# A change to a kernel

A Trainium2 kernel in raw Bass. Each change is traced through the code before it is run; then its result is given, and at the end why.

## The inputs

From the reference program:

~~~python
kernel_name = 'mk_early_fusion_d1_tok_img256_r4_c775e1'
~~~

The reference program's inputs, by name, type and shape:

~~~text
x: float32 [16, 1, 96, 96]
txt: float32 [16, 128, 64]
L0_tok_conv_w: float32 [4, 1, 2, 2]
L0_tok_conv_b: float32 [4]
L0_tok_wq: float32 [64, 64]
L0_tok_bq: float32 [64]
L0_tok_wk: float32 [64, 64]
L0_tok_bk: float32 [64]
L0_tok_wv: float32 [64, 64]
L0_tok_bv: float32 [64]
L0_tok_wo: float32 [64, 64]
L0_tok_bo: float32 [64]
L0_attn_base_phases: float32 [2048, 64]
L0_attn_Wk1: float32 [64, 64]
L0_attn_bk1: float32 [64]
L0_attn_Wk2: float32 [64, 32]
L0_attn_bk2: float32 [32]
L0_attn_Wq1: float32 [64, 64]
L0_attn_bq1: float32 [64]
L0_attn_Wq2: float32 [64, 32]
L0_attn_bq2: float32 [32]
L0_attn_Wvc: float32 [64, 64]
L0_attn_bvc: float32 [64]
L0_attn_Wvp: float32 [64, 64]
L0_attn_bvp: float32 [64]
L0_attn_Wg1: float32 [64, 16]
L0_attn_bg1: float32 [16]
L0_attn_Wg2: float32 [16, 2]
L0_attn_bg2: float32 [2]
L0_attn_ln_g: float32 [64]
L0_attn_ln_b: float32 [64]
L0_attn_Wo: float32 [64, 64]
L0_attn_bo: float32 [64]
L0_ffn_Wg: float32 [64, 8]
L0_ffn_bg: float32 [8]
L0_ffn_W1: float32 [8, 64, 256]
L0_ffn_b1: float32 [8, 256]
L0_ffn_W2: float32 [8, 256, 64]
L0_ffn_b2: float32 [8, 64]
~~~

## The kernel

This version passes the check below. Parts that the changes do not touch are left out, as marked.

~~~python
from contextlib import ExitStack
import numpy as np
import concourse.bass as bass
from concourse import mybir
F32 = mybir.dt.float32
F32R = mybir.dt.float32r
ACT = mybir.ActivationFunctionType
ALU = mybir.AluOpType
AX = mybir.AxisListType
B, IMG, D, TXT = 16, 96, 64, 128
CH = 4
PATCH = (IMG // 2) ** 2 // D
SI = CH * PATCH
SC = SI // 2
L = SI + TXT
NP = B // 2
COLS = NP * L
NWIN = COLS // 128
GW = [3, 4, 4, 4, 2]
NG = len(GW)
# ... lines 21 to 26 stand in the diff
MEND = MOFF[2] + L - 256
TAIL = L - 256
EPS = 1e-5
WARM_UP = 6
CONV = [(0, 2), (2, 4), (4, 8)]
CONV_SET = [0, 0, 1, 1, 2, 2, 2, 2]
LAST_PAIR = [(GC[g] + 128 * GW[g] - 1) // L for g in range(NG)]
# ... lines 34 to 37 left out
ROUND = 1.5 * 2.0 ** 23
PI32 = 3.1415925
COL = {}
# ... lines 41 to 43 left out
    COL[_name] = (sum(n for _, n in COL.values()), _n)
# ... lines 45 to 53 left out
BANKS = {
    "qkv": [(0, 1)] * NP, "scores": [(2 + 2 * (b % 2),) for b in range(NP)], "mix": [(7,)] * NP,
    "tok_out": [(6,)] * NP, "hidden": [(2,)] * NP, "values": [(0,)] * NP, "content": [(1,)] * NP,
    "phases": [(4,)] * NP, "memory": [(2 + 2 * (b % 2),) for b in range(NP)], "recall": [(1,)] * NP,
# ... lines 58 to 64 stand in the diff
PAIR_AT = {
    "qkv": (0, 0), "scores": (1, 1), "exps": (1, 4.7), "probs_n": (2, 0.5), "probs_t": (2, 4.5),
    "mix": (3, 3), "tok_out": (4, 4), "hidden": (9, 8), "phases": (10, 7.5), "phase_abs": (11, 0.4),
# ... lines 68 to 75 left out
FIRST_AT = {
# ... lines 77 to 80 left out
LATER_AT = {
# ... lines 82 to 85 left out
EXPERT_AT = {
# ... lines 87 to 91 left out
EXPERTS = 28
LN1_SHIFT = [0, 0, 0, 0, 0]
SHIFT = [0, 1, 1, 1, 1]
def make_plan():
    plan = []
# ... lines 97 to 100 left out
    plan += [(0.5 + t // 2, 0.01, "taps", t) for t in range(6)]
    for b in range(NP):
        plan += [(slot + b, order, stage, b) for stage, (slot, order) in PAIR_AT.items()]
# ... lines 104 to 116 stand in the diff
                 w2_d, b2_d, sel_d, out):
    with ExitStack() as ctx:
        def sb(name, shape, dt=F32):
            return ctx.enter_context(nc.sbuf_tensor(name, shape, dt))
        def sem(name):
            return ctx.enter_context(nc.semaphore(name))
# ... lines 123 to 126 left out
        ident = sb("ident", [128, 128])
# ... lines 128 to 133 left out
        w1 = sb("w1", [128, E * HID])
        w2 = sb("w2", [128, 16, 64])
        b2 = sb("b2", [16, 128])
        minus_half = sb("minus_half", [128, 8])
        phase = sb("phase", [128, 2, L])
        turns = sb("turns", [128, L])
        turn_p = sb("turn_p", [128, 2, L])
        turn_n = sb("turn_n", [128, 2, L])
        arena = sb("arena", [128, 4, 1024])
        flat = arena[:, :, :].rearrange("p a b -> p (a b)")
# ... lines 144 to 165 stand in the diff
        xn = sb("xn", [128, 2, 512])
        xn2 = sb("xn2", [128, 2, 512])
        xt = sb("xt", [128, COLS])
# ... lines 169 to 176 left out
        wo_c = sb("wo_c", [128, 128])
        bo_b = sb("bo_b", [128, 64])
        shift = sb("shift", [128, 2])
        hid = sb("hid", [128, 2, 2, L])
        trig = sb("trig", [128, 2, COLS])
        vc = sb("vc", [128, NP, 384])
        cons = trig[:, 0, :]
        ones = sb("ones", [128, 2 * L])
# ... lines 185 to 194 left out
        lg = sb("lg", [128, 8, 8])
        eq = sb("eq", [128, 8, 8])
        k1 = sb("k1", [128, 2, 8, 8])
        k2 = sb("k2", [128, 2, 8, 8])
        top = sb("top", [128, 4, 8])
# ... lines 200 to 210 stand in the diff
                                          "txt", "ident", "mask", "w1", "w2", "b2", "diag")}
        S = {n: sem(n) for n in (
# ... lines 213 to 215 left out
            "zeros", "hid_mm", "hid_sb", "vp_mm", "vp_used", "vc_mm", "vc_sb", "ph_mm", "ph_sb",
            "ph_abs", "trig_sb", "cum_sb", "pos_sb", "reduced", "base_abs", "base_trig", "base_n", "consts",
# ... lines 218 to 230 stand in the diff
            return pix[:, v, tap, PATCH * (lo - 4 * v):PATCH * (hi - 4 * v)].rearrange("p (b s) -> p b s", s=PATCH)
        def col(name, i=0, lo=0, hi=128):
            c = COL[name][0] + i
            return cols[lo:hi, c:c + 1]
# ... lines 235 to 242 left out
        def blocks(ap, width=64):
            return ap.rearrange("p (k d) -> p k d", d=width)
        def spread(ap, n, width=64):
            return ap.unsqueeze(2).to_broadcast([128, n, width])
        def over(ap, n):
            return ap.unsqueeze(1).to_broadcast([128, n, ap.shape[-1]])
        def nb(g):
            return 2 * GW[g]
        def cut(g):
            return slice(GC[g], GC[g] + 128 * GW[g])
        def added(g, e):
            return (E - 1) * g + e
        def xt_steps(g):
            return [range(w, min(w + 2, GW[g])) for w in range(0, GW[g], 2)]
        XT_DONE = [sum(len(xt_steps(k)) for k in range(g + 1)) for g in range(NG)]
# ... lines 258 to 260 left out
        def _(sp):
# ... lines 262 to 268 left out
            for h in range(2):
# ... lines 270 to 273 left out
                sp.dma_start(gate_w[r, h, :], spl_cols("gate")[r, :]).then_inc(ld["diag"], 16)
            sp.dma_start(attw[:, :], attw_d).then_inc(ld["attw"], 16)
            sp.dma_start(mask[:, 0:MOFF[2]], const_d[:, 128:128 + MOFF[2]]).then_inc(ld["mask"], 16)
            sp.dma_start(mask[128 - TAIL:128, MOFF[2]:MEND], const_d[0:TAIL, 128 + MOFF[2]:128 + MEND])\
                .then_inc(ld["mask"], 16)
            sp.dma_start(mask[0:128 - TAIL, MOFF[2]:MEND], const_d[TAIL:128, 128 + MOFF[2]:128 + MEND])\
                .then_inc(ld["mask"], 16)
# ... lines 281 to 303 stand in the diff
                        sp.dma_start(dst.rearrange("(w p) d -> p w d", p=128), src).then_inc(S["stored"], 16)
            sp.wait_ge(S["stored"], 16 * 2 * NG)
        @block.gpsimd
        def _(pool):
            steps = [0]
            def link(ins):
                steps[0] += 1
                ins.then_inc(S["pchain"], 1)
                pool.wait_ge(S["pchain"], steps[0])
            link(pool.memset(ones[:, :], 1.0))
            pool.memset(ones[:, L:L + 1], 0.0).then_inc(S["consts"], 1)
            link(pool.memset(minus_half[:, :], -0.5))
            link(pool.memset(vc_w[:, :, :], 0.0))
# ... lines 317 to 327 stand in the diff
                                   minus_half[:, 0:nb(g)], ALU.pow).then_inc(rstd_ok[kind], 1)
            for stage, i in PLAN["pool"]:
# ... lines 330 to 344 left out
                elif stage == "streams":
                    pool.wait_ge(S["cum_sb"], i + 1)
                    link(pool.tensor_tensor(cum[:, i % 2, :, :], cum[:, i % 2, :, :], turn_n[:, :, :], ALU.mult))
                    pool.tensor_tensor(h0s[:, i, :], cum[:, i % 2, 0, :], cum[:, i % 2, 1, :],
                                       ALU.add).then_inc(S["pos_sb"], 1)
                elif stage == "ln2_stats":
# ... lines 351 to 363 stand in the diff
            act.dma_start(ident[:, :], const_d[:, 0:128]).then_inc(ld["ident"], 16)
            act.dma_start(rows[:, :], rows_d).then_inc(ld["rows"], 16)
            act.dma_start(phase[:, :, :], phase_d).then_inc(ld["phase"], 16)
# ... lines 367 to 369 left out
            def first_tap(s):
                lo, hi = CONV[s]
# ... lines 372 to 376 left out
            for stage, i in PLAN["act"]:
# ... lines 378 to 475 left out
                elif stage == "route_t":
                    act.wait_ge(S["route_d"], i + 1)
                    act.activation(tl[:, i, 0:nb(i)], dl[:, i, 0:nb(i)], ACT.Tanh, scale=0.5)\
                        .then_inc(S["route_t"], 1)
                elif stage == "bias_t":
# ... lines 481 to 507 stand in the diff
            steps = [0]
            def link(ins):
                steps[0] += 1
                ins.then_inc(S["vchain"], 1)
                dve.wait_ge(S["vchain"], steps[0])
            dve.wait_ge(ld["cols"], 16)
            dve.wait_ge(ld["pix0"], 16)
            def conv_tap(s, tap):
                lo, hi = CONV[s]
# ... lines 517 to 557 left out
            def pick(n, values, one_hot, best):
                link(dve.tensor_reduce(best, values, AX.X, ALU.max))
                link(dve.tensor_tensor(eq[:, 0:n, :], values, spread(best, n, 8), ALU.is_equal))
                link(dve.tensor_tensor(eq[:, 0:n, :], eq[:, 0:n, :], over(row("rank"), n), ALU.mult))
                link(dve.tensor_reduce(top[:, 3, 0:n], eq[:, 0:n, :], AX.X, ALU.max))
                link(dve.tensor_tensor(one_hot, eq[:, 0:n, :], spread(top[:, 3, 0:n], n, 8), ALU.is_equal))
            for stage, i in PLAN["dve"]:
# ... lines 565 to 678 left out
                elif stage == "attn_out":
# ... lines 680 to 683 left out
                    dve.tensor_tensor(blocks(ns[:, i % 2, 0:n]), blocks(ps[:, bank("attn_out", i), 0:n]), spread(rstd[:, 1, i, 0:nb(i)], nb(i)),
                                      ALU.mult).then_inc(S["h1_ps"], 1)
                    dve.wait_ge(S["h1_ps"], i + 1)
                    dve.tensor_tensor(res[:, cut(i)], ns[:, i % 2, 0:n], res[:, cut(i)], ALU.add).then_inc(S["h1_sb"], 1)
                elif stage == "ln3_stats":
# ... lines 689 to 745 stand in the diff
            reader = {}
            def take(bank, read_out, count):
                if bank in reader:
                    pe.wait_ge(*reader[bank])
                reader[bank] = (S[read_out], count)
# ... lines 751 to 754 left out
            for stage, i in PLAN["pe"]:
# ... lines 756 to 817 left out
                        take(bank(stage, i, s), "xt2_sb" if second else "xt_sb", XT_DONE[i] - len(xt_steps(i)) + s + 1)
# ... lines 819 to 918 left out
                elif stage == "route":
                    pe.wait_ge(S["xt2_sb"], XT_DONE[i])
                    take(bank("route", i), "lg_sb", i + 1)
                    for w in range(GW[i]):
                        c = GC[i] + 128 * w
                        ins = pe.matmul(ps[:, bank("route", i), 16 * w:16 * w + 16], xt[:, c:c + 128], diag(gate_w),
# ... lines 925 to 932 stand in the diff
                    pe.wait_ge(S["centre"], 1)
                    pe.wait_ge(S["fold_in"], 1)
                    take(bank("fold", i), "bo_b", 1)
                    pe.matmul(ps[:, bank("fold", i), 0:128], centre[:, :], wo_g[:, :], start=True, stop=True)
                    pe.matmul(ps[:, bank("fold", i), 128:192], ln_b[:, :], attw[0:64, 128:192], start=True, stop=True)\
                        .then_inc(S["fold_mm"], 1)
                elif stage == "bias_t":
                    pe.wait_ge(ld["b2"], 16)
                    pe.wait_ge(ld["ident"], 16)
# ... lines 942 to 980 stand in the diff
def _diagonal(a):
    out = np.zeros((128, 128), np.float32)
# ... lines 983 to 985 left out
def kernel(**inputs):
# ... lines 987 to 996 left out
    col = {
# ... lines 998 to 1050 left out
~~~

## The check

Each version is built for the chip and then run in the instruction-level simulator with its race detector on. The run must end, and the outputs must be finite and agree with the reference within bounds. A version can fail by a data race, a semaphore race, a deadlock, NaN or inf, wrong values, a read of memory that it has not written, or a refusal by the build. The simulator fills memory that was never written with NaN and refuses most reads of bytes that still belong to an earlier tile. The race detector takes semaphore waits and drains, with what follows from them, as order. Queue order serves between TensorE's matmuls and transposes, except in the row-tile case below; on another engine it does not order a compute instruction's write after an earlier compute instruction's read, whatever the distance. It also counts as data races, when nothing orders them, two engines on one PSUM bank and 32-partition quadrant, reads included; two matmuls from different row tiles of one tiling mode into one bank and quadrant; and two Pool instructions in which different Q7 cores both read or both write the same 16 partitions, the cores being counted from each operand's start partition. A wait on an engine's compute instruction covers its earlier compute instructions. Most reads of SBUF or PSUM bytes last written under another tensor's name are refused, padding included.

## Change 1, to the kernel above

~~~diff
--- before.py
+++ after.py
@@ -21,6 +21,18 @@
 GC = [128 * sum(GW[:g]) for g in range(NG)]
 assert sum(GW) == NWIN
 E, HID = 8, 256
+SG = [1, 2]
+DG = [0, 3, 4]
+NS, ND = len(SG), len(DG)
+assert sorted(SG + DG) == list(range(NG)) and all(GW[g] == 4 for g in SG)
+TILE = 512
+CAP = 256 * 4 * NS
+NU = ((2 * CAP + E * (TILE - 1)) // TILE + 1) // 2
+SLOTS = E * CAP + (2 * NU - 2 * CAP // TILE) * TILE
+WROW = HID + 132
+STEPS = [("dense", e) for e in range(E)] + [("unit", u) for u in range(NU)]
+STEPS += [("dense", d) for d in range(E, E * ND)]
+STEP_OF = {name: n for n, name in enumerate(STEPS)}
 MCH = [(m, min(128, L - m)) for m in range(0, L, 128)]
 CHUNK = [(0, 0), (128, 128), (L - 128, 256)]
 MOFF = [0, L, 2 * L - 128]
@@ -58,7 +70,8 @@
     "h0_t": [(6,)] * NG, "xn_t": [(7, 6)] * NG, "mix_gate": [(6,)] * NG, "combine": [(6, 7)] * NG,
     "norm_s": [(6,)] * NG, "attn_out": [(7,)] * NG, "xn2_t": [(7, 6)] * NG, "route": [(6,)] * NG,
     "weights_t": [(6,)] * NG, "finish": [(7,)] * NG, "bias_t": [(6,)], "fold": [(7,)],
-    "expert": [(0, 2)] * (NG * E), "expert_out": [(4 + i % 2,) for i in range(NG * E)],
+    "expert": [(0, 2)] * len(STEPS), "expert_out": [(4 + i % 2,) for i in range(len(STEPS))],
+    "rank": [(6,)] * NS, "unit_t": [(7,)] * NU, "unit_b": [(6,)] * NU,
 }
 def bank(stage, i, k=0):
     return BANKS[stage][i][k]
@@ -104,13 +117,22 @@
     plan += [(slot, order, "trig", b) for b, (slot, order) in enumerate(TRIG_AT)]
     for g in range(NG):
         plan += [(slot + LAST_PAIR[g] + LN1_SHIFT[g], order, stage, g) for stage, (slot, order) in LN1_AT.items()]
-        start = EXPERTS + E * g
-        steps = FIRST_AT if g == 0 else LATER_AT
-        plan += [(slot + start + SHIFT[g], order, stage, g) for stage, (slot, order) in steps.items()]
-        for e in range(E):
-            plan += [(slot + start + e, order, stage, E * g + e) for stage, (slot, order) in EXPERT_AT.items()]
-        plan += [(start + SHIFT[g] - 2, 10.2, "wide", g), (start + E + 1, 10.7, "finish", g),
-                 (start + E + 1, 10.8, "store", g)]
+        plan += [(28 + LAST_PAIR[g] + slot / 8, order, stage, g) for stage, (slot, order) in FIRST_AT.items()
+                 if stage != "weights_t"]
+        if g in SG:
+            plan += [(28.2 + LAST_PAIR[g], 1, "rank", SG.index(g)), (28.2 + LAST_PAIR[g], 2, "scatter", SG.index(g))]
+        else:
+            plan += [(30 + LAST_PAIR[g], 11, "weights_t", g), (63 if g == DG[2] else 30 + LAST_PAIR[g], 12, "wide", g)]
+    for n, (kind, d) in enumerate(STEPS):
+        t = 45 + n
+        plan += [(t, 4, "expert", n), (t + 1, 5, "expert_out", n)]
+        if kind == "unit":
+            plan += [(t - 2, 1, "load", d), (t - 1, 1, "unit_t", d), (t + 2, 3, "unit_b", d), (t + 2, 4, "ystore", d)]
+        elif d % E == E - 1:
+            plan += [(t + 1, 6, "finish", DG[d // E]), (t + 1, 7, "store", DG[d // E])]
+    plan.append((44, 0, "tiles", 0))
+    for k in range(NS):
+        plan += [(63 + 3 * k, 1, "gather", k), (67 + 3 * k, 2, "merge", k), (67 + 3 * k, 3, "store", SG[k])]
     return [(stage, i) for _, _, stage, i in sorted(plan)]
 PLAN = {name: make_plan() for name in ("sp", "pool", "act", "dve", "pe")}
 def fusion_block(nc, x_a, x_b, cols_d, tokw_d, phase_d, rows_d, attw_d, spl_d, txt_d, const_d, w1_d,
@@ -144,22 +166,30 @@
         hidden_e = arena
         pix = flat[:, 0:1152].rearrange("p (v t b s) -> p v t (b s)", v=2, t=4, b=4)
         table = sb("table", [128, 1])
+        nought = flat[:, 2048:3072]
         centre, wo_g = flat[:, 1152:1280], flat[:, 1280:1408]
         ln_b = flat[0:64, 1408:1536]
-        featf = sb("feat", [128, NP, SI])
+        early = sb("early", [128, 5632])
+        def part(lo, *shape):
+            n = int(np.prod(shape))
+            names = "abcd"[:len(shape)]
+            sizes = {names[k]: shape[k] for k in range(1, len(shape))}
+            return early[:, lo:lo + n].rearrange(f"p ({' '.join(names)}) -> p {' '.join(names)}", **sizes)
+        featf = part(0, NP, SI)
         feat = featf[:, :, :].rearrange("p b (c s) -> p b c s", c=CH)
-        qs = sb("qs", [128, 3, SI])
-        ks = sb("ks", [128, 3, SI])
+        qs, ks = part(1152, 3, SI), part(1584, 3, SI)
         y = sb("y", [128, 2, 2, L])
         cum = sb("cum", [128, 2, 2, L])
-        vs = sb("vs", [128, 4, 256])
-        probs = sb("probs", [128, 2, 4, SI])
-        probs_t = sb("probs_t", [128, 2, 2, 2 * SI])
+        vs = part(2016, 4, 256)
+        probs, probs_t = part(3040, 2, 4, SI), part(4192, 2, 2, 2 * SI)
         mem = sb("mem", [128, 2, 2, MEND])
         negmax = sb("negmax", [128, 2, 4])
         rsum = sb("rsum", [128, 2, 4])
         rinv = sb("rinv", [128, 2, 4])
-        mixed = sb("mixed", [128, 2, SI])
+        mixed = part(5344, 2, SI)
+        xs = part(0, 3, 4, 128)
+        wu = part(1536, 3, 2, WROW)
+        xg = part(1536 + 6 * WROW, 2, TILE)
         h0s = sb("h0s", [128, NP, L])
         h0f = h0s[:, :, :].rearrange("p b l -> p (b l)")
         res = sb("res", [128, NWIN * 128])
@@ -200,11 +230,47 @@
         dl = sb("dl", [128, NG, 8])
         tl = sb("tl", [128, NG, 8])
         wsp = sb("wsp", [128, 4, 16])
+        picks = sb("picks", [128, NS, 2, 8, E])
+        chosen = sb("chosen", [128, NS, 64])
+        before = sb("before", [128, 128])
+        home = sb("home", [128, E])
+        home_2 = sb("home_2", [128, E])
+        tile_no = sb("tile_no", [128, 2 * NU])
+        keep = sb("keep", [128, E, 9])
+        upto = sb("upto", [128, NS, E, 9])
+        rank = sb("rank", [128, 8, 8])
+        at = sb("at", [128, 2, 8, 8])
+        slot = sb("slot", [128, NS, 2, 8], mybir.dt.uint32)
+        share = sb("share", [128, NS, 2, 8])
+        row_f = sb("row_f", [128, NS, 2, 8])
+        y_row = sb("y_row", [128, NS, 2, 8], mybir.dt.uint32)
+        lead = sb("lead", [128, E])
+        odds = sb("odds", [128, 2, 8])
+        gaps = sb("gaps", [128, NS, 2, 8])
+        tiles = sb("tiles", [128, E])
+        jump = sb("jump", [128, E])
+        ends = sb("ends", [128, E])
+        past = turns[:, 0:2 * NU * E].rearrange("p (t e) -> p t e", e=E)
+        moved = phase[:, 0, 0:2 * NU * E].rearrange("p (t e) -> p t e", e=E)
+        gap_of = phase[:, 1, 0:128 * NS].rearrange("p (r e) -> p r e", e=E)
+        owner = sb("owner", [128, 2 * NU])
+        moves = sb("moves", [128, 2 * NU])
+        where = sb("where", [128, NU, 4], mybir.dt.int32)
+        back = vc[:, :, :].rearrange("p b c -> p (b c)")[:, 0:1024 * NS].rearrange("p (g j c) -> p g j c", g=NS, j=2)
+        x_slots = nc.dram_tensor("x_slots", [SLOTS, 64], F32, kind="Internal").ap()
+        y_slots = nc.dram_tensor("y_slots", [2 * NU * TILE, 64], F32, kind="Internal").ap()
+        w_of = nc.dram_tensor("w_of", [E, 128, WROW], F32, kind="Internal").ap()
         wt = sb("wt", [64, 2, 128])
         scaled = sb("scaled", [128, 2, 512])
         acc = sb("acc", [128, 2, 512])
-        b2_col = sb("b2_col", [128, E])
-        wide = sb("wide", [128, 2, E, 512])
+        b2_col = sb("b2_col", [128, E, 2])
+        wide_1 = sb("wide_1", [128, E, 128 * GW[DG[1]]])
+        wide_m = sb("wide_m", [128, E * 128 * max(GW[DG[0]], GW[DG[2]])])
+        wide_0 = wide_m[:, 0:E * 128 * GW[DG[0]]].rearrange("p (e c) -> p e c", e=E)
+        wide_2 = wide_m[:, 0:E * 128 * GW[DG[2]]].rearrange("p (e c) -> p e c", e=E)
+        wide = [wide_0, wide_1, wide_2]
+        yt = wide_m[:, 0:2 * TILE].rearrange("p (n c) -> p n c", n=2)
+        ys = wide_m[:, 2 * TILE:4 * TILE].rearrange("p (n c) -> p n c", n=2)
         rows_of = [nc.dram_tensor(f"rows_of{g}", [16, 128 * GW[g]], F32, kind="Internal").ap() for g in range(NG)]
         ps = ctx.enter_context(nc.psum_tensor("ps", [128, 8, 512], F32))
         ld = {n: sem("ld_" + n) for n in ("pix0", "pix1", "pix2", "cols", "tokw", "phase", "rows", "attw", "spl",
@@ -218,13 +284,18 @@
             "mem_mm", "mem_sb", "rec_mm", "rec_sb", "comb_mm", "comb_sb", "ns_mm", "ns_sb",
             "ao_mm", "h1_ps", "h1_sb", "lg_mm", "route_d", "route_t", "route_w", "wt_mm", "wt_sb", "b2_mm", "b2_sb",
             "e1_mm", "gelu", "e2_mm", "scaled_sb", "acc_sb", "stored",
-            "tap0", "rows_out", "centre", "fold_in", "fold_mm", "wo_c", "bo_b", "shift",
+            "tap0", "rows_out", "chosen", "rk_mm", "ranks", "slots", "where", "w_of", "y_rows", "nought",
+            "clear", "ut_mm", "xg_sb", "yt_sb", "ub_mm", "ys_sb", "merged", "centre", "fold_in", "fold_mm", "wo_c", "bo_b", "shift",
             "fin_mm", "out_sb", "vchain", "pchain", "lg_sb")}
         wide_ld = [sem(f"wide_ld{q}") for q in range(E // 2)]
         var_ok = [sem(f"var{k}") for k in range(3)]
         centred = [sem(f"centred{k}") for k in range(3)]
         rstd_ok = [sem(f"rstd{k}") for k in range(3)]
         xn_ok = [sem(f"xn{k}") for k in range(3)]
+        y_st = [sem(f"y_st{k}") for k in range(2)]
+        scat = [sem(f"scat{k}") for k in range(NS)]
+        gath = [sem(f"gath{k}") for k in range(NS)]
+        unit_ld = [sem(f"unit_ld{k}") for k in range(3)]
         def pixels(s, tap):
             lo, hi = CONV[s]
             v = lo // 4
@@ -281,23 +352,64 @@
             sp.dma_start(w1[:, :], w1_d).then_inc(ld["w1"], 16)
             sp.dma_start(w2[:, :, :], w2_d).then_inc(ld["w2"], 16)
             sp.dma_start(b2[:, :], b2_d[0:16, :]).then_inc(ld["b2"], 16)
+            table_of = w_of.rearrange("e p c -> p e c")
+            b1 = COL["b1"][0]
+            sp.dma_start(table_of[:, :, 0:HID], w1_d.rearrange("p (e c) -> p e c", e=E)).then_inc(S["w_of"], 16)
+            sp.dma_start(table_of[:, :, HID:HID + 128], w2_d.rearrange("p (e c) d -> p e (c d)", e=E))\
+                .then_inc(S["w_of"], 16)
+            sp.dma_start(table_of[:, :, HID + 128:HID + 130], cols_d[:, b1:b1 + 2 * E].rearrange("p (e c) -> p e c", e=E))\
+                .then_inc(S["w_of"], 16)
+            sp.wait_ge(S["nought"], 1)
+            sp.dma_start(x_slots.rearrange("(p r) d -> p (r d)", p=128).rearrange("p (n c) -> p n c", c=1024),
+                         nought.unsqueeze(1).to_broadcast([128, SLOTS // 2048, 1024])).then_inc(S["clear"], 16)
             for stage, i in PLAN["sp"]:
-                if stage == "wide":
-                    n = 128 * GW[i]
-                    sp.wait_ge(S["wt_sb"], i + 1)
+                if stage == "bias_t":
+                    sp.wait_ge(S["b2_sb"], 1)
+                    sp.dma_start(table_of[:, :, HID + 130:HID + 132], b2_col[:, :, :]).then_inc(S["w_of"], 16)
+                elif stage == "load":
+                    if i == 0:
+                        sp.wait_ge(S["w_of"], 16 * 4)
+                        sp.wait_ge(S["tok_mm"], NP)
+                        sp.wait_ge(S["where"], 1)
+                        for k in range(NS):
+                            sp.wait_ge(scat[k], 16 * 16)
+                    if i >= 3:
+                        sp.wait_ge(S["yt_sb"], i - 2)
+                    for h in range(2):
+                        first = sp.value_load(where[0:1, i, h:h + 1], min_val=0, max_val=SLOTS - TILE)
+                        e = sp.value_load(where[0:1, i, 2 + h:3 + h], min_val=0, max_val=E - 1)
+                        sp.dma_start(xs[:, i % 3, :, 64 * h:64 * h + 64], x_slots[bass.ds(first, TILE), :]
+                                     .rearrange("(c p) d -> p c d", p=128)).then_inc(unit_ld[i % 3], 16)
+                        sp.dma_start(wu[:, i % 3, h, :], w_of[bass.ds(e, 1), :, :].rearrange("a p d -> p (a d)"))\
+                            .then_inc(unit_ld[i % 3], 16)
+                elif stage == "ystore":
+                    sp.wait_ge(S["ys_sb"], i + 1)
+                    for h in range(2):
+                        first = TILE * (2 * i + h)
+                        sp.dma_start(y_slots[first:first + TILE, :].rearrange("(c p) d -> p c d", p=128),
+                                     ys[:, i % 2, :].rearrange("p (c h d) -> p c h d", h=2, d=64)[:, :, h, :])\
+                            .then_inc(y_st[i % 2], 16)
+                elif stage == "wide":
+                    n, k = 128 * GW[i], DG.index(i)
+                    sp.wait_ge(S["wt_sb"], k + 1)
                     for w in range(GW[i]):
-                        sp.dma_start(rows_of[i][:, 128 * w:128 * w + 128], wt[16 * w:16 * w + 16, i % 2, :])\
+                        sp.dma_start(rows_of[i][:, 128 * w:128 * w + 128], wt[16 * w:16 * w + 16, k % 2, :])\
                             .then_inc(S["rows_out"], 16)
-                    if i >= 2:
-                        sp.wait_ge(S["scaled_sb"], E * (i - 1))
-                    sp.wait_ge(S["rows_out"], 16 * sum(GW[:i + 1]))
+                    if k == 2:
+                        sp.wait_ge(S["scaled_sb"], E)
+                        for n_ in range(2):
+                            sp.wait_ge(y_st[n_], 32 * ((NU + 1 - n_) // 2))
+                    sp.wait_ge(S["rows_out"], 16 * sum(GW[g] for g in DG[:k + 1]))
                     for q in range(E // 2):
                         for h in range(2):
                             src = rows_of[i][8 * h + 2 * q:8 * h + 2 * q + 2, :].unsqueeze(0).to_broadcast([64, 2, n])
-                            sp.dma_start(wide[64 * h:64 * h + 64, i % 2, 2 * q:2 * q + 2, 0:n], src)\
+                            sp.dma_start(wide[k][64 * h:64 * h + 64, 2 * q:2 * q + 2, :], src)\
                                 .then_inc(wide_ld[q], 16)
                 elif stage == "store":
-                    sp.wait_ge(S["out_sb"], i + 1)
+                    if i in SG:
+                        sp.wait_ge(S["merged"], SG.index(i) + 1)
+                    else:
+                        sp.wait_ge(S["out_sb"], DG.index(i) + 1)
                     for h in range(2):
                         dst = out[COLS * h + GC[i]:COLS * h + GC[i] + 128 * GW[i], :]
                         src = res[:, cut(i)].rearrange("p (w h d) -> p w h d", h=2, d=64)[:, :, h, :]
@@ -317,11 +429,22 @@
             link(pool.memset(g1_w[:, :, :], 0.0))
             link(pool.memset(wsp[:, :, :], 0.0))
             pool.memset(gate_w[:, :, :], 0.0).then_inc(S["zeros"], 1)
+            pool.memset(nought, 0.0).then_inc(S["nought"], 1)
             link(pool.memset(centre[:, :], 0.0))
             pool.memset(centre[0:64, 0:64], -1.0 / 64)
             link(pool.memset(centre[64:128, 64:128], -1.0 / 64))
             pool.wait_ge(ld["ident"], 16)
             pool.tensor_tensor(centre[:, :], centre[:, :], ident[:, :], ALU.add).then_inc(S["centre"], 1)
+            link(pool.iota(home[:, :], [[CAP, E]], base=0, channel_multiplier=0,
+                           allow_small_or_imprecise_dtypes=True))
+            link(pool.iota(home_2[:, :], [[2 * CAP, E]], base=1 - TILE, channel_multiplier=0,
+                           allow_small_or_imprecise_dtypes=True))
+            link(pool.iota(tile_no[:, :], [[1, 2 * NU]], base=0, channel_multiplier=0,
+                           allow_small_or_imprecise_dtypes=True))
+            link(pool.memset(keep[:, :, :], 1.0))
+            link(pool.memset(keep[:, :, 0:1], 0.0))
+            link(pool.affine_select(before[:, :], ones[:, 0:128], [[1, 128]], ALU.is_gt, 0.0, base=0,
+                                    channel_multiplier=-1))
             def root(kind, g):
                 pool.wait_ge(var_ok[kind], g + 1)
                 pool.tensor_tensor(rstd[:, kind, g, 0:nb(g)], vare[:, kind, g, 0:nb(g)],
@@ -351,13 +474,34 @@
                     root(1, i)
                 elif stage == "ln3_stats":
                     root(2, i)
-                elif stage == "expert_out" and i % E > 0:
-                    g, e = divmod(i, E)
-                    pool.wait_ge(S["scaled_sb"], i + 1)
+                elif stage == "expert_out" and STEPS[i][0] == "dense" and STEPS[i][1] % E > 0:
+                    d = STEPS[i][1]
+                    k, e = divmod(d, E)
+                    n = 128 * GW[DG[k]]
+                    pool.wait_ge(S["scaled_sb"], d + 1)
                     if e >= 2:
-                        pool.wait_ge(S["acc_sb"], added(g, e - 1))
-                    pool.tensor_tensor(acc[:, g % 2, 0:128 * GW[g]], acc[:, g % 2, 0:128 * GW[g]],
-                                       scaled[:, i % 2, 0:128 * GW[g]], ALU.add).then_inc(S["acc_sb"], 1)
+                        pool.wait_ge(S["acc_sb"], added(k, e - 1))
+                    pool.tensor_tensor(acc[:, k % 2, 0:n], acc[:, k % 2, 0:n], scaled[:, d % 2, 0:n], ALU.add)\
+                        .then_inc(S["acc_sb"], 1)
+                elif stage == "scatter":
+                    if i == 0:
+                        pool.wait_ge(S["clear"], 16)
+                    pool.wait_ge(S["slots"], i + 1)
+                    pool.wait_ge(xn_ok[2], SG[i] + 1)
+                    for k in range(8):
+                        for j in range(2):
+                            pool.indirect_dma_start(x_slots, bass.IndirectOffsetOnAxis(ap=slot[:, i, j, k:k + 1], axis=0),
+                                                    xn2[:, SG[i] % 2, 64 * k:64 * k + 64], None).then_inc(scat[i], 16)
+                elif stage == "gather":
+                    pool.wait_ge(S["y_rows"], 1)
+                    for k in range(2):
+                        pool.wait_ge(y_st[k], 32 * ((NU + 1 - k) // 2))
+                    pool.wait_ge(S["rec_mm"], NP)
+                    for k in range(8):
+                        for j in range(2):
+                            pool.indirect_dma_start(back[:, i, j, 64 * k:64 * k + 64], None, y_slots,
+                                                    bass.IndirectOffsetOnAxis(ap=y_row[:, i, j, k:k + 1], axis=0))\
+                                .then_inc(gath[i], 16)
         @block.scalar
         def _(act):
             act.dma_start(cols[:, :], cols_d).then_inc(ld["cols"], 16)
@@ -481,27 +625,45 @@
                     act.wait_ge(S["b2_mm"], 1)
                     for h in range(2):
                         r = slice(64 * h, 64 * h + 64)
-                        ins = act.activation(b2_col[r, :], ps[r, bank("bias_t", i), E * h:E * h + E], ACT.Copy)
+                        ins = act.activation(b2_col[r, :, :], ps[r, bank("bias_t", i), E * h:E * h + E].unsqueeze(2)
+                                             .to_broadcast([64, E, 2]), ACT.Copy)
                     ins.then_inc(S["b2_sb"], 1)
                 elif stage == "weights_t":
-                    act.wait_ge(S["wt_mm"], i + 1)
+                    k = DG.index(i)
+                    act.wait_ge(S["wt_mm"], k + 1)
+                    if k >= 2:
+                        act.wait_ge(S["rows_out"], 16 * sum(GW[g] for g in DG[:k - 1]))
+                    act.activation(wt[:, k % 2, :], ps[0:64, bank("weights_t", i), 0:128], ACT.Copy)\
+                        .then_inc(S["wt_sb"], 1)
+                elif stage == "unit_t":
+                    act.wait_ge(S["ut_mm"], i + 1)
                     if i >= 2:
-                        act.wait_ge(S["rows_out"], 16 * sum(GW[:i - 1]))
-                    act.activation(wt[:, i % 2, :], ps[0:64, bank("weights_t", i), 0:128], ACT.Copy)\
-                        .then_inc(S["wt_sb"], 1)
+                        act.wait_ge(S["e1_mm"], 2 * STEP_OF["unit", i - 2] + 2)
+                    act.activation(xg[:, i % 2, :], ps[:, bank("unit_t", i), 0:TILE], ACT.Copy).then_inc(S["xg_sb"], 1)
+                elif stage == "expert" and STEPS[i][0] == "unit":
+                    u = STEPS[i][1]
+                    for j in range(2):
+                        k = 2 * i + j
+                        act.wait_ge(S["e1_mm"], k + 1)
+                        act.wait_ge(S["e2_mm"], i - 1)
+                        for h in range(2):
+                            ins = act.activation(hidden_e[:, k % 4, TILE * h:TILE * h + TILE], ps[:, bank("expert", i, j) + h, 0:TILE],
+                                                 ACT.Gelu, bias=wu[:, u % 3, h, HID + 128 + j:HID + 129 + j])
+                        ins.then_inc(S["gelu"], 1)
                 elif stage == "expert":
-                    g = i // E
-                    n = 128 * GW[g]
+                    d = STEPS[i][1]
+                    n = 128 * GW[DG[d // E]]
                     if i == 0:
                         act.wait_ge(S["conv"], 36)
                         act.wait_ge(S["fold_mm"], 1)
+                        act.wait_ge(S["clear"], 16)
                     for j in range(2):
                         k = 2 * i + j
                         act.wait_ge(S["e1_mm"], k + 1)
                         if i >= 2:
                             act.wait_ge(S["e2_mm"], i - 1)
                         act.activation(hidden_e[:, k % 4, 0:2 * n].rearrange("p (h t) -> p h t", h=2),
-                                       ps[:, bank("expert", i, j):bank("expert", i, j) + 2, 0:n], ACT.Gelu, bias=col("b1", 2 * (i % E) + j))\
+                                       ps[:, bank("expert", i, j):bank("expert", i, j) + 2, 0:n], ACT.Gelu, bias=col("b1", 2 * (d % E) + j))\
                             .then_inc(S["gelu"], 1)
         @block.vector
         def _(dve):
@@ -689,57 +851,139 @@
                     dve.wait_ge(S["h1_sb"], i + 1)
                     if i >= 2:
                         dve.wait_ge(S["xt2_mm"], XT_DONE[i - 2])
+                    if i - 2 in SG:
+                        dve.wait_ge(scat[SG.index(i - 2)], 16 * 16)
                     moments(2, i, res[:, cut(i)], xn2[:, i % 2, :])
                 elif stage == "ln3_norm":
                     normalise(2, i, xn2[:, i % 2, :]).then_inc(xn_ok[2], 1)
                 elif stage == "route":
                     n = nb(i)
                     dve.wait_ge(S["lg_mm"], i + 1)
-                    if i >= 2:
-                        dve.wait_ge(S["route_w"], i - 1)
+                    if i in SG:
+                        one, two = picks[:, SG.index(i), 0, :, :], picks[:, SG.index(i), 1, :, :]
+                    else:
+                        k = DG.index(i)
+                        one, two = k1[:, k % 2, 0:n, :], k2[:, k % 2, 0:n, :]
+                        if k >= 2:
+                            dve.wait_ge(S["route_w"], k - 1)
                     dve.tensor_tensor(lg[:, 0:n, :], blocks(ps[:, bank("route", i), 0:8 * n], 8), over(row("bg"), n), ALU.add)\
                         .then_inc(S["lg_sb"], 1)
                     dve.wait_ge(S["lg_sb"], i + 1)
-                    pick(n, lg[:, 0:n, :], k1[:, i % 2, 0:n, :], top[:, 0, 0:n])
-                    link(dve.scalar_tensor_tensor(out=lg[:, 0:n, :], in0=k1[:, i % 2, 0:n, :], scalar=-3.0e38,
+                    pick(n, lg[:, 0:n, :], one, top[:, 0, 0:n])
+                    link(dve.scalar_tensor_tensor(out=lg[:, 0:n, :], in0=one, scalar=-3.0e38,
                                                   in1=lg[:, 0:n, :], op0=ALU.mult, op1=ALU.add))
-                    pick(n, lg[:, 0:n, :], k2[:, i % 2, 0:n, :], top[:, 1, 0:n])
+                    pick(n, lg[:, 0:n, :], two, top[:, 1, 0:n])
                     dve.tensor_tensor(dl[:, i, 0:n], top[:, 0, 0:n], top[:, 1, 0:n], ALU.subtract)\
                         .then_inc(S["route_d"], 1)
+                    if i in SG:
+                        dve.tensor_tensor(chosen[:, SG.index(i), :].rearrange("p (k e) -> p k e", e=E), one, two,
+                                          ALU.add).then_inc(S["chosen"], 1)
+                elif stage == "rank":
+                    dve.wait_ge(S["rk_mm"], i + 1)
+                    b0 = bank("rank", i)
+                    link(dve.tensor_tensor_scan(upto[:, i, :, :].rearrange("p e k -> p (e k)"),
+                                                keep[:, :, :].rearrange("p e k -> p (e k)"), ps[:, b0, 64:136], 0.0,
+                                                ALU.mult, ALU.add))
+                    dve.tensor_tensor(rank[:, :, :], blocks(ps[:, b0, 0:64], E),
+                                      upto[:, i, :, 0:8].rearrange("p e k -> p k e"), ALU.add).then_inc(S["ranks"], 1)
+                    dve.wait_ge(S["ranks"], i + 1)
+                    link(dve.tensor_tensor(at[:, :, :, :], picks[:, i, :, :, :],
+                                           rank[:, :, :].unsqueeze(1).to_broadcast([128, 2, 8, 8]), ALU.mult))
+                    link(dve.tensor_reduce(row_f[:, i, :, :], at[:, :, :, :], AX.X, ALU.add))
+                    dve.tensor_copy(slot[:, i, :, :], row_f[:, i, :, :]).then_inc(S["slots"], 1)
+                elif stage == "tiles":
+                    dve.wait_ge(S["ranks"], NS)
+                    dve.wait_ge(S["slots"], NS)
+                    dve.wait_ge(S["base_n"], 1)
+                    last = upto[:, NS - 1, :, 8]
+                    link(dve.scalar_tensor_tensor(out=ends[:, :], in0=last, scalar=2.0, in1=home_2[:, :],
+                                                  op0=ALU.mult, op1=ALU.subtract))
+                    link(dve.tensor_scalar(ends[:, :], ends[:, :], 0.5 / TILE, ROUND, ALU.mult, ALU.add))
+                    link(dve.tensor_scalar(tiles[:, :], ends[:, :], ROUND, None, ALU.subtract))
+                    dve.tensor_scalar(jump[:, :], tiles[:, :], -float(TILE), float(CAP), ALU.mult, ALU.add)
+                    link(dve.tensor_tensor_scan(ends[:, :], ones[:, 0:E], tiles[:, :], 0.0, ALU.mult, ALU.add))
+                    link(dve.tensor_tensor(past, over(ends[:, :], 2 * NU), spread(tile_no[:, :], 2 * NU, E),
+                                           ALU.is_le))
+                    dve.tensor_reduce(owner[:, :], past, AX.X, ALU.add)
+                    link(dve.tensor_tensor(moved, past, over(jump[:, :], 2 * NU), ALU.mult))
+                    link(dve.tensor_reduce(moves[:, :], moved, AX.X, ALU.add))
+                    dve.tensor_scalar(where[:, :, 2:4], owner[:, :].rearrange("p (u h) -> p u h", h=2), float(E - 1),
+                                      None, ALU.min)
+                    dve.tensor_tensor(lead[:, :], ends[:, :], tiles[:, :], ALU.subtract)
+                    dve.scalar_tensor_tensor(out=where[:, :, 0:2],
+                                             in0=tile_no[:, :].rearrange("p (u h) -> p u h", h=2),
+                                             scalar=float(TILE), in1=moves[:, :].rearrange("p (u h) -> p u h", h=2),
+                                             op0=ALU.mult, op1=ALU.add).then_inc(S["where"], 1)
+                    dve.wait_ge(S["where"], 1)
+                    link(dve.scalar_tensor_tensor(out=lead[:, :], in0=lead[:, :], scalar=float(TILE), in1=home[:, :],
+                                                  op0=ALU.mult, op1=ALU.subtract))
+                    link(dve.tensor_tensor(gap_of, picks[:, :, :, :, :].rearrange("p g j k e -> p (g j k) e"),
+                                           over(lead[:, :], 16 * NS), ALU.mult))
+                    link(dve.tensor_reduce(gaps[:, :, :, :].rearrange("p g j k -> p (g j k)"), gap_of, AX.X, ALU.add))
+                    dve.tensor_tensor(y_row[:, :, :, :], row_f[:, :, :, :], gaps[:, :, :, :], ALU.add)\
+                        .then_inc(S["y_rows"], 1)
+                elif stage == "merge":
+                    dve.wait_ge(gath[i], 16 * 16)
+                    both = back[:, i, :, :].rearrange("p j (k d) -> p (j k) d", d=64)
+                    link(dve.tensor_tensor(both, both, spread(share[:, i, :, :].rearrange("p j k -> p (j k)"), 16), ALU.mult))
+                    link(dve.tensor_tensor(back[:, i, 0, :], back[:, i, 0, :], back[:, i, 1, :], ALU.add))
+                    dve.tensor_tensor(res[:, cut(SG[i])], res[:, cut(SG[i])], back[:, i, 0, :], ALU.add)\
+                        .then_inc(S["merged"], 1)
+                elif stage == "route_t" and i in SG:
+                    dve.wait_ge(S["route_t"], i + 1)
+                    dve.tensor_scalar(share[:, SG.index(i), 0, :], tl[:, i, :], 0.5, 0.5, ALU.mult, ALU.add)
+                    link(dve.tensor_scalar(share[:, SG.index(i), 1, :], tl[:, i, :], -0.5, 0.5, ALU.mult, ALU.add))
                 elif stage == "route_t":
-                    n = nb(i)
+                    n, k = nb(i), DG.index(i)
+                    one, two = k1[:, k % 2, 0:n, :], k2[:, k % 2, 0:n, :]
                     dve.wait_ge(S["route_t"], i + 1)
-                    dve.tensor_scalar(top[:, 0, 0:n], tl[:, i, 0:n], 0.5, 0.5, ALU.mult, ALU.add)
-                    link(dve.tensor_scalar(top[:, 1, 0:n], tl[:, i, 0:n], -0.5, 0.5, ALU.mult, ALU.add))
-                    dve.tensor_tensor(k1[:, i % 2, 0:n, :], k1[:, i % 2, 0:n, :], spread(top[:, 0, 0:n], n, 8), ALU.mult)
-                    link(dve.tensor_tensor(k2[:, i % 2, 0:n, :], k2[:, i % 2, 0:n, :], spread(top[:, 1, 0:n], n, 8), ALU.mult))
-                    if i >= 1:
-                        dve.wait_ge(S["wt_mm"], i)
+                    dve.tensor_scalar(odds[:, 0, 0:n], tl[:, i, 0:n], 0.5, 0.5, ALU.mult, ALU.add)
+                    link(dve.tensor_scalar(odds[:, 1, 0:n], tl[:, i, 0:n], -0.5, 0.5, ALU.mult, ALU.add))
+                    dve.tensor_tensor(one, one, spread(odds[:, 0, 0:n], n, 8), ALU.mult)
+                    link(dve.tensor_tensor(two, two, spread(odds[:, 1, 0:n], n, 8), ALU.mult))
+                    if k >= 1:
+                        dve.wait_ge(S["wt_mm"], k)
                     dve.tensor_tensor(wsp[:, 0:GW[i], :].rearrange("p w (h e) -> p w h e", h=2),
-                                      k1[:, i % 2, 0:n, :].rearrange("p (w h) e -> p w h e", h=2),
-                                      k2[:, i % 2, 0:n, :].rearrange("p (w h) e -> p w h e", h=2), ALU.add)\
-                        .then_inc(S["route_w"], 1)
+                                      one.rearrange("p (w h) e -> p w h e", h=2),
+                                      two.rearrange("p (w h) e -> p w h e", h=2), ALU.add).then_inc(S["route_w"], 1)
+                elif stage == "unit_b":
+                    dve.wait_ge(S["ub_mm"], i + 1)
+                    if i >= 2:
+                        dve.wait_ge(y_st[i % 2], 32 * (i // 2))
+                    dve.tensor_copy(ys[:, i % 2, :], ps[:, bank("unit_b", i), 0:TILE]).then_inc(S["ys_sb"], 1)
+                elif stage == "expert_out" and STEPS[i][0] == "unit":
+                    u = STEPS[i][1]
+                    dve.wait_ge(S["e2_mm"], i + 1)
+                    if u == 0:
+                        dve.wait_ge(S["scaled_sb"], E)
+                    if u >= 2:
+                        dve.wait_ge(S["ub_mm"], u - 1)
+                    for h in range(2):
+                        r = slice(64 * h, 64 * h + 64)
+                        ins = dve.tensor_scalar(yt[r, u % 2, :], ps[r, bank("expert_out", i), 0:TILE],
+                                                wu[r, u % 3, h, HID + 130:HID + 131], None, ALU.add)
+                    ins.then_inc(S["yt_sb"], 1)
                 elif stage == "expert_out":
-                    g, e = divmod(i, E)
-                    n = 64 * nb(g)
+                    d = STEPS[i][1]
+                    k, e = divmod(d, E)
+                    n = 128 * GW[DG[k]]
                     dve.wait_ge(S["e2_mm"], i + 1)
-                    dve.wait_ge(wide_ld[e // 2], 32 * (g + 1))
+                    dve.wait_ge(wide_ld[e // 2], 32 * (k + 1))
                     if i == 0:
                         dve.wait_ge(S["b2_sb"], 1)
                     if e == 0:
-                        if g >= 2:
-                            dve.wait_ge(S["fin_mm"], g - 1)
-                        total = acc[:, g % 2, 0:n]
+                        if k >= 2:
+                            dve.wait_ge(S["fin_mm"], k - 1)
+                        total = acc[:, k % 2, 0:n]
                     else:
-                        if i >= 3:
-                            dve.wait_ge(S["acc_sb"], added(g, max(e - 2, 0)))
-                        total = scaled[:, i % 2, 0:n]
-                    dve.scalar_tensor_tensor(out=total, in0=ps[:, bank("expert_out", i), 0:n], scalar=b2_col[:, e:e + 1],
-                                             in1=wide[:, g % 2, e, 0:n], op0=ALU.add, op1=ALU.mult)\
-                        .then_inc(S["scaled_sb"], 1)
+                        if d >= 3:
+                            dve.wait_ge(S["acc_sb"], added(k, max(e - 2, 0)))
+                        total = scaled[:, d % 2, 0:n]
+                    dve.scalar_tensor_tensor(out=total, in0=ps[:, bank("expert_out", i), 0:n], scalar=b2_col[:, e, 0:1],
+                                             in1=wide[k][:, e, :], op0=ALU.add, op1=ALU.mult).then_inc(S["scaled_sb"], 1)
                 elif stage == "finish":
                     n = 64 * nb(i)
-                    dve.wait_ge(S["fin_mm"], i + 1)
+                    dve.wait_ge(S["fin_mm"], DG.index(i) + 1)
                     dve.tensor_tensor(res[:, cut(i)], ps[:, bank("finish", i), 0:n], res[:, cut(i)], ALU.add).then_inc(S["out_sb"], 1)
         @block.tensor
         def _(pe):
@@ -925,8 +1169,8 @@
                                         start=True, stop=True)
                     ins.then_inc(S["lg_mm"], 1)
                 elif stage == "weights_t":
-                    pe.wait_ge(S["route_w"], i + 1)
-                    take(bank("weights_t", i), "wt_sb", i + 1)
+                    pe.wait_ge(S["route_w"], DG.index(i) + 1)
+                    take(bank("weights_t", i), "wt_sb", DG.index(i) + 1)
                     pe.transpose(ps[0:64, bank("weights_t", i), 0:128], wsp[:, :, :].rearrange("p w k -> p (w k)"), ident[:, :])\
                         .then_inc(S["wt_mm"], 1)
                 elif stage == "fold":
@@ -942,39 +1186,79 @@
                     take(bank("bias_t", i), "b2_sb", 1)
                     pe.transpose(ps[:, bank("bias_t", i), 0:16], b2[:, :], ident[0:16, 0:16]).then_inc(S["b2_mm"], 1)
                 elif stage == "finish":
-                    pe.wait_ge(S["acc_sb"], added(i, E - 1))
-                    take(bank("finish", i), "out_sb", i + 1)
+                    k = DG.index(i)
+                    pe.wait_ge(S["acc_sb"], added(k, E - 1))
+                    take(bank("finish", i), "out_sb", k + 1)
                     for w in range(GW[i]):
-                        ins = pe.transpose(ps[:, bank("finish", i), 128 * w:128 * w + 128], acc[:, i % 2, 128 * w:128 * w + 128],
+                        ins = pe.transpose(ps[:, bank("finish", i), 128 * w:128 * w + 128], acc[:, k % 2, 128 * w:128 * w + 128],
                                            ident[:, :])
                     ins.then_inc(S["fin_mm"], 1)
+                elif stage == "rank":
+                    pe.wait_ge(S["chosen"], i + 1)
+                    if i >= 1:
+                        pe.wait_ge(S["ranks"], i)
+                    take(bank("rank", i), "ranks", i + 1)
+                    m, b0 = chosen[:, i, :], bank("rank", i)
+                    pe.matmul(ps[:, b0, 0:64], before[:, :], m, start=True, stop=True)
+                    area = ps[:, b0, 64:136].rearrange("p (e k) -> p k e", k=9)
+                    pe.matmul(area[:, 1:9, :], ones[:, 0:128], m.rearrange("p (k e) -> p k e", e=E), start=True, stop=True)
+                    pe.matmul(area[:, 0, :], ident[:, :], home[:, :] if i == 0 else upto[:, i - 1, :, 8],
+                              start=True, stop=True).then_inc(S["rk_mm"], 1)
+                elif stage == "unit_t":
+                    pe.wait_ge(unit_ld[i % 3], 64 * (i // 3 + 1))
+                    take(bank("unit_t", i), "xg_sb", i + 1)
+                    for c in range(4):
+                        ins = pe.transpose(ps[:, bank("unit_t", i), 128 * c:128 * c + 128], xs[:, i % 3, c, :], ident[:, :])
+                    ins.then_inc(S["ut_mm"], 1)
+                elif stage == "unit_b":
+                    pe.wait_ge(S["yt_sb"], i + 1)
+                    take(bank("unit_b", i), "ys_sb", i + 1)
+                    for c in range(4):
+                        ins = pe.transpose(ps[:, bank("unit_b", i), 128 * c:128 * c + 128], yt[:, i % 2, 128 * c:128 * c + 128],
+                                           ident[:, :])
+                    ins.then_inc(S["ub_mm"], 1)
                 elif stage == "expert":
-                    g = i // E
-                    n = 128 * GW[g]
-                    if i == 0:
-                        pe.wait_ge(ld["w1"], 16)
-                    pe.wait_ge(S["xt2_sb"], XT_DONE[g])
+                    kind, d = STEPS[i]
+                    if kind == "unit":
+                        n = TILE
+                        pe.wait_ge(S["xg_sb"], d + 1)
+                    else:
+                        g = DG[d // E]
+                        n = 128 * GW[g]
+                        if d == 0:
+                            pe.wait_ge(ld["w1"], 16)
+                        pe.wait_ge(S["xt2_sb"], XT_DONE[g])
                     for j in range(2):
                         take(bank("expert", i, j), "gelu", 2 * i + j + 1)
                         take(bank("expert", i, j) + 1, "gelu", 2 * i + j + 1)
-                        c = 128 * (2 * (i % E) + j)
+                        c = 128 * (2 * (d % E) + j)
                         for h in range(2):
                             r = slice(64 * h, 64 * h + 64)
-                            ins = pe.matmul(ps[:, bank("expert", i, j) + h, 0:n], w1[r, c:c + 128], xt[r, GC[g]:GC[g] + n],
-                                            start=True, stop=True)
+                            if kind == "unit":
+                                w, x = wu[r, d % 3, h, 128 * j:128 * j + 128], xg[r, d % 2, :]
+                            else:
+                                w, x = w1[r, c:c + 128], xt[r, GC[g]:GC[g] + n]
+                            ins = pe.matmul(ps[:, bank("expert", i, j) + h, 0:n], w, x, start=True, stop=True)
                         ins.then_inc(S["e1_mm"], 1)
                 elif stage == "expert_out":
-                    g = i // E
-                    n = 128 * GW[g]
+                    kind, d = STEPS[i]
                     pe.wait_ge(S["gelu"], 2 * i + 2)
-                    take(bank("expert_out", i), "scaled_sb", i + 1)
-                    if i == 0:
-                        pe.wait_ge(ld["w2"], 16)
+                    if kind == "unit":
+                        n = TILE
+                        take(bank("expert_out", i), "yt_sb", d + 1)
+                    else:
+                        n = 128 * GW[DG[d // E]]
+                        take(bank("expert_out", i), "scaled_sb", d + 1)
+                        if d == 0:
+                            pe.wait_ge(ld["w2"], 16)
                     for j in range(2):
                         for h in range(2):
-                            ins = pe.matmul(ps[64 * h:64 * h + 64, bank("expert_out", i), 0:n], w2[:, 2 * (i % E) + j, :],
-                                            hidden_e[:, (2 * i + j) % 4, n * h:n * h + n],
-                                            start=(j == 0), stop=(j == 1))
+                            if kind == "unit":
+                                w = wu[:, d % 3, h, HID + 64 * j:HID + 64 * j + 64]
+                            else:
+                                w = w2[:, 2 * (d % E) + j, :]
+                            ins = pe.matmul(ps[64 * h:64 * h + 64, bank("expert_out", i), 0:n], w,
+                                            hidden_e[:, (2 * i + j) % 4, n * h:n * h + n], start=(j == 0), stop=(j == 1))
                     ins.then_inc(S["e2_mm"], 1)
 def _stack(a):
     return np.concatenate([a, a], axis=0)
~~~

### Trace

1. Hunks in order.
 - Constants: `SG=[1,2]`, `DG=[0,3,4]`, `CAP`, `NU`, `SLOTS`, `STEPS`.
 - Banks: `expert`, `expert_out` by step; `rank` 6, `unit_t` 7, `unit_b` 6.
 - Plan: dense steps, unit steps, scatter, gather, merge, `wide` slots.
 - Buffers: `nought` in `arena`; `early` holding `featf`, `qs`, `ks`, `vs`, `probs`, `mixed` and also `xs`, `wu`, `xg`; routing tables; `past`, `moved`, `gap_of`, `back` on older tensors; `wide` as `wide_1` and `wide_m` (also `yt`, `ys`).
 - Semaphores: `scat`, `gath`, `unit_ld`, `y_st` and many in `S`; `wide_ld` unchanged.
 - sp, Pool, ScalarE, VectorE and TensorE bodies follow the new stages.

2. Sizes. PATCH=36, SI=144, L=272, COLS=2176, NWIN=17. CAP=2048. NU=((4096+8*511)//512+1)//2=8, so 16 tiles; at most 15 are needed. SLOTS=16384+8*512=20480. An unused tile 15 with 8 tiles in use starts at 15*512+16384-4096=19968=SLOTS-TILE, within bounds. The clear writes 128 x 10 x 1024 = 20480*64 elements, so unused rows read zero. The bounds hold.

3. Does `early` overlap live data? `xs` 0..1536, `wu` 1536..3864, `xg` 3864..4888 lie over `featf` (0..1152), `qs`, `ks`, `vs`, `probs` and part of `probs_t` (4192..5344). `load` 0 does `sp.wait_ge(S["tok_mm"], NP)`, which follows the mix matmuls. The name is one tensor. Other readers of `featf` stand in lines left out; nothing printed contradicts the wait.

4. Ranking arithmetic. `before[p,j]` is 1 for j>p, so the first matmul counts earlier tokens in a block. `keep` is 0 at k=0, so the scan restarts at `home` or at the previous `upto[...,8]`. Three `start=True` matmuls share bank 6 but none accumulates; the Trainium skill's PSUM page says such a start clears bits, not data. Columns 64..135 are all written. `tiles`: (2n+511)/1024 rounded gives 0 for n=0, 1 for 1 and 512, 2 for 513. Correct.

5. Who writes `before`, `home`, `keep` before the `rank` stage reads them? Pool makes them ahead of `root`, whose `rstd_ok` leads through `xn_ok`, `xt2_sb` and `route` to `chosen`. Ordered.

6. Clear and scatter. `nought` is `flat[:,2048:3072]`; `hidden_e` is written only after `act.wait_ge(S["clear"], 16)`, and Pool waits `clear` before scattering. `scat[i]` takes 8*2 DMAs of 16 = 256, and the wait is `16 * 16`: a total per semaphore. `xn2` reuse for groups 3 and 4 waits `scat[0]`, `scat[1]`. Closed.

7. Units. `unit_ld[i%3]` gets 4*16=64 per load; TensorE waits `64 * (i // 3 + 1)`. Load 3 waits `yt_sb` 1, which follows TensorE's wait for load 0, so no increment of load 3 can serve that wait. Load 7 waits `yt_sb` 5, unit 4 finished. `y_st`: unit 2 waits 32 on `y_st[0]`, and `ystore` 2 follows `ys_sb` 3, after that wait. No cycle: load i at slot 51+i waits on unit i-3's `expert_out`, also slot 51+i, before TensorE's `unit_t` i at 52+i.

8. `wide_m` sharing. `yt` unit 0 waits `scaled_sb` 8, so `wide_0` is finished. The write of `wide_2` waits `y_st` 32*4 on both, and each `ystore` follows the read of `yt`. The data side is closed.

9. Does the same care cover `wide_ld`? Producer, for every k: `sp.dma_start(wide[k][64 * h:..., 2 * q:2 * q + 2, :], src).then_inc(wide_ld[q], 16)`, two DMAs, 32 per k. Consumer: `dve.wait_ge(wide_ld[e // 2], 32 * (k + 1))`. For k=0, e=0 that is `wide_ld[0] >= 32`. LAST_PAIR is 1,3,5,7,7, so `wide` for group 0 (k=0) stands at slot 31 and for group 3 (k=1) at slot 37; the first `expert_out` is at slot 46.

10. What stands between the two issues? For k=1 sp waits `wt_sb` 2 and `rows_out` 16*(3+4)=112. These count the weight rows going out, not the broadcasts coming back. The branch `if k == 2` is skipped. `wt_sb` 2 comes from `route_w` 2, VectorE's `route_t` of group 3, which precedes `expert_out` 0 in the plan (about slot 35 against 46), so VectorE has not yet waited on `wide_ld` for k=0. sp never waits on it either.

11. So four increments of 16 on `wide_ld[0]`, two of k=0 and two of k=1, are unordered with the wait for 32. One of k=0 plus one of k=1 meets it while half of `wide_0` has not landed. Does one queue order them? The Trainium skill's DMA page says completion is not FIFO per issuing engine, and warns that two in-flight DMAs sharing a semaphore can pass a wait early. All four `q` are exposed.

12. Did the removed code have a protection? The old plan put `wide` of group 1 at 36+1-2=35, with the first group's experts starting about slot 28, so `wt_sb` 2 could follow VectorE's waits on `wide_ld` for group 0. The exact `LATER_AT` and `EXPERT_AT` slots are left out. The new plan moves both `wide` stages ahead of all experts, which loses any such order.

13. The third pass repeats it: `wide` k=2 waits `scaled_sb` 8 and the `y_st` totals. Those need `unit_b` 7 at slot 62 order 3, before `expert_out` d=8 at 62 order 5. So increments of k=2 can mix with the waits for 64 of k=1.

14. Remaining. `acc_sb` counts by `added(k, e)`: k=1, e=1 waits 7, the end of k=0; correct. `gath[i]` is one per group; `merge` waits the total 256. `back` needs 2048 of `vc`'s 3072 columns and waits `rec_mm`. `past` and `moved` rest on `base_n`, whose producer is left out.

15. Weighing: the routing, aliasing and unit pipeline close as far as printed. The shared `wide_ld` counts do not, on any schedule, because no wait separates k=0's increments from k=1's. In simulation the values may still land in time, so the forecast is that the race detector reports the semaphore; the residual doubt is how it treats DMAs of one queue and the lines left out.

Verdict before the run: it fails with a semaphore race (chance of passing: 21 in 100).

### Result

The version passed the check.

## Why change 1 passed

A near version failed with a semaphore race:

~~~text
SemaphoreRace: DVE (I-2388) waits for semaphore $194 scat >= 256, which can be met by Pool (I-737) (incremented it to 16), Pool (I-740) (incremented it to 32), Pool (I-743) (incremented it to 48), Pool (I-746) (incremented it to 64), Pool (I-749) (incremented it to 80), Pool (I-752) (incremented it to 96), Pool (I-755) (incremented it to 112), Pool (I-758) (incremented it to 128), Pool (I-761) (incremented it to 144), Pool (I-764) (incremented it to 160), Pool (I-767) (incremented it to 176), Pool (I-770) (incremented it to 192), Pool (I-773) (incremented it to 208), Pool (I-776) (incremented it to 224), Pool (I-779) (incremented it to 240), Pool (I-782) (incremented it to 256) and also by P [cut]
~~~

From that version to this one (the hunks that bear on the fault; 4 others are left out):

~~~diff
--- before.py
+++ after.py
@@ -284,5 +285,5 @@
             "ao_mm", "h1_ps", "h1_sb", "lg_mm", "route_d", "route_t", "route_w", "wt_mm", "wt_sb", "b2_mm", "b2_sb",
             "e1_mm", "gelu", "e2_mm", "scaled_sb", "acc_sb", "stored",
-            "tap0", "rows_out", "chosen", "rk_mm", "ranks", "slots", "scat", "where", "w_of", "y_rows", "nought",
+            "tap0", "rows_out", "chosen", "rk_mm", "ranks", "slots", "where", "w_of", "y_rows", "nought",
             "clear", "ut_mm", "xg_sb", "yt_sb", "ub_mm", "ys_sb", "merged", "centre", "fold_in", "fold_mm", "wo_c", "bo_b", "shift",
             "fin_mm", "out_sb", "vchain", "pchain", "lg_sb")}
@@ -293,4 +294,5 @@
         xn_ok = [sem(f"xn{k}") for k in range(3)]
         y_st = [sem(f"y_st{k}") for k in range(2)]
+        scat = [sem(f"scat{k}") for k in range(NS)]
         gath = [sem(f"gath{k}") for k in range(NS)]
         unit_ld = [sem(f"unit_ld{k}") for k in range(3)]
@@ -370,5 +372,6 @@
                         sp.wait_ge(S["tok_mm"], NP)
                         sp.wait_ge(S["where"], 1)
-                        sp.wait_ge(S["scat"], 16 * 16 * NS)
+                        for k in range(NS):
+                            sp.wait_ge(scat[k], 16 * 16)
                     if i >= 3:
                         sp.wait_ge(S["yt_sb"], i - 2)
@@ -489,5 +492,5 @@
                         for j in range(2):
                             pool.indirect_dma_start(x_slots, bass.IndirectOffsetOnAxis(ap=slot[:, i, j, k:k + 1], axis=0),
-                                                    xn2[:, SG[i] % 2, 64 * k:64 * k + 64], None).then_inc(S["scat"], 16)
+                                                    xn2[:, SG[i] % 2, 64 * k:64 * k + 64], None).then_inc(scat[i], 16)
                 elif stage == "gather":
                     pool.wait_ge(S["y_rows"], 1)
@@ -850,5 +853,5 @@
                         dve.wait_ge(S["xt2_mm"], XT_DONE[i - 2])
                     if i - 2 in SG:
-                        dve.wait_ge(S["scat"], 256 * (SG.index(i - 2) + 1))
+                        dve.wait_ge(scat[SG.index(i - 2)], 16 * 16)
                     moments(2, i, res[:, cut(i)], xn2[:, i % 2, :])
                 elif stage == "ln3_norm":
~~~

The nearest break is the scatter. `scat[i]` gets 8*2 increments of 16, so `dve.wait_ge(scat[SG.index(i - 2)], 16 * 16)` asks for the semaphore's whole total, and no other increment can meet it.

In the near version both scatters raised one `scat`. `ln3_stats` of group 3 waited for 256. Before its second scatter the `scatter` branch waits only on `S["slots"]` and `xn_ok[2]`, neither a completion of the first scatter. The message lists the increments to 256, "and also by P" before the cut: likely Pool's second scatter. Its rule: a wait must not be reachable by increments that nothing orders after the wait or after those intended.

Each `wide_ld[q]` counts all three rounds on one semaphore and passes. The likely closing line is `sp.wait_ge(S["rows_out"], 16 * sum(GW[g] for g in DG[:k + 1]))`: it asks for the full count so far, which includes row DMAs issued on sp after round k-1's broadcasts. By the check's stated rule, a wait on an engine's compute instruction covers its earlier compute ones. If that rule also covers the DMAs of one queue, round k-1's increments precede round k's. No run isolates this line (not run).

The trace in hindsight. Steps 10, 11, 13 and 15 went wrong. Step 10 says the waits "count the weight rows going out, not the broadcasts coming back". The rows of k=1 are issued after the broadcasts of k=0 on the same queue, and the wait for 112 includes them.

Step 11 used the DMA page's warning that completion is not FIFO per issuing engine. The page's example there is a later DMA on fewer SDMA engines than an earlier one. Its other warning needs two DMAs in flight on one semaphore, and the wait for 112 likely keeps the two rounds apart. Here the slowest dims are 16 for the rows and 64 for the broadcasts, so by that page both likely use all 16, and each strongly ordered increment lands after that engine's earlier writes (not run on a chip).

Step 13 repeats the error: k=2 waits for 16*(3+4+2)=144. Step 15 rests its verdict on the same error when it says that "no wait separates k=0's increments from k=1's". The passing version has neither fault. Step 6 closed the scatter correctly.

To carry over. When one semaphore counts several DMA rounds, look between rounds for a wait on the completion of any later DMA of the same queue, and check that both use all 16 SDMA engines. Without such a wait, and with nothing else that orders the later increments after the partial wait or after the increments it counts, a partial count like 256 of 512 is a semaphore race.
